# A change to a kernel

A Trainium2 kernel in raw Bass. Each change is traced through the code before it is run; then its result is given, and at the end why.

## The inputs

The reference program's inputs, by name, type and shape:

~~~text
x: float32 [4, 512, 512]
ctx_512: float32 [4, 512, 128]
L0_xattn_W0: float32 [8, 128, 64]
L0_xattn_a_self0: float32 [8, 64]
L0_xattn_a_neigh0: float32 [8, 64]
L0_xattn_b0: float32 [8, 64]
L0_xattn_W1: float32 [8, 512, 64]
L0_xattn_a_self1: float32 [8, 64]
L0_xattn_a_neigh1: float32 [8, 64]
L0_xattn_b1: float32 [8, 64]
L0_ffn_gate_w: float32 [64, 512]
L0_ffn_gate_up_proj: float32 [64, 512, 384]
L0_ffn_down_proj: float32 [64, 192, 512]
L0_ffn_shared_gate_w: float32 [384, 512]
L0_ffn_shared_up_w: float32 [384, 512]
L0_ffn_shared_down_w: float32 [512, 384]
~~~

## The kernel

This version passes the check below. Parts that the changes do not touch are left out, as marked.

~~~python
from contextlib import ExitStack
import concourse.bass as bass
import concourse.mybir as mybir
F32 = mybir.dt.float32
U32 = mybir.dt.uint32
I32 = mybir.dt.int32
F16 = mybir.dt.float16
ALU = mybir.AluOpType
ACT = mybir.ActivationFunctionType
AX_X = mybir.AxisListType.X
P = 128
B, N, D = 4, 512, 512
FIN, H, O = 128, 8, 64
T = B * N
NT = T // P
TB = N // P
KC = D // P
E, TOPK, CAP = 64, 6, 128
I = 192
# ... lines 20 to 46 left out
def allocate(nc, ctx, k):
    def sb(name, shape, dt=F32):
        return ctx.enter_context(nc.sbuf_tensor(name, shape, dt))
# ... lines 50 to 68 left out
    k.psum = [ctx.enter_context(nc.psum_tensor(f"bank{i}", [P, 512], F32)) for i in range(8)]
def main_block(nc, k, a):
    with ExitStack() as ctx:
        def sb(name, shape, dt=F32):
            return ctx.enter_context(nc.sbuf_tensor(name, shape, dt))
        def sem(name):
            return ctx.enter_context(nc.semaphore(name))
        with ExitStack() as early:
            def er(name, shape, dt=F32):
                return early.enter_context(nc.sbuf_tensor(name, shape, dt))
            gate_raw = er("gate_raw", [E, D])
            raw = er("raw", [P, 2 * SC, D])
            raw_down = er("raw_down", [P, KC, SI])
            absw0 = er("absw0", [P, H * O], F16)
            absw1 = er("absw1", [P, H, KC, O], F16)
        xnT = sb("xnT", [P, KC, T])
        top = sb("top", [P, NT, 8])
        top_ix = sb("top_ix", [P, NT, 8], U32)
        node = sb("node", [P, NT], U32)
        node2 = sb("node2", [P, NT], U32)
        sumsq = sb("sumsq", [P, NT])
        gap = sb("gap", [P, NT])
        rowstat = sb("rowstat", [P, 2])
        small = sb("small", [H, 5, O])
        bounds = sb("bounds", [H, 8])
        f = sb("f", [1, 16])
        b0t = sb("b0t", [P, KC])
        bn = sb("bn", [P, TB, 6])
        negmean = sb("negmean", [P, TB])
        shift = sb("shift", [P, 2, TB])
        digit_i = sb("digit_i", [P, SHI], I32)
        token_i = sb("token_i", [P, NT], I32)
        table = sb("table", [P, E], U32)
        token_of = sb("token_of", [P, E])
        spare = sb("spare", [P, E])
        spare2 = sb("spare2", [P, E])
        with ExitStack() as early:
            square = early.enter_context(nc.sbuf_tensor("square", [P, 2, D], F16))
        sg = sb("sg", [P, 2, N])
        shid0 = sb("shid0", [P, SC, N])
        with ExitStack() as first:
            def at(name, shape, dt=F32):
                return first.enter_context(nc.sbuf_tensor(name, shape, dt))
            w0 = at("w0", [P, H * O])
            w1 = at("w1", [P, H, KC, O])
            b1bc = at("b1bc", [P, H * O])
            ctxT = at("ctxT", [P, 2, N])
            h1T = at("h1T", [P, 2, KC, N])
            ex1 = at("ex1", [P, 2, N])
# ... lines 118 to 126 stand in the diff
            cross2 = at("cross2", [P, EG, SLO, 8], F16)
            wts = at("wts", [P, 2, TB, E])
            seltok = at("seltok", [P, 2, TB, E], F16)
            lgT = at("lgT", [E, N])
            below = at("below", [P, TB, E])
            ex = at("ex", [P, TB, E])
            topc = at("topc", [P, TB])
            esum = at("esum", [P, TB])
            rsum = at("rsum", [P, TB])
            key = at("key", [P, TB, E + 2])
            ktop = at("ktop", [P, TB, 8])
            krep = at("krep", [P, TB, E + 2])
            sel = at("sel", [P, NT, E], F16)
            seen = at("seen", [P, B, E], F16)
            part = at("part", [P, 2, E], F16)
            hi = at("hi", [P, TB, E], F16)
            lo = at("lo", [P, TB, E], F16)
            ones_hi = at("ones_hi", [P, TB, EG, SHI, 8], F16)
            ones_lo = at("ones_lo", [P, TB, SLO, E], F16)
            rest = at("rest", [P, E], F16)
            resttok = at("resttok", [P, E], F16)
            rhi = at("rhi", [P, E], F16)
            rlo = at("rlo", [P, E], F16)
            rows = at("rows", [P, 2, TB, D])
        gu_w = sb("gu_w", [P, U, KC, 2 * I])
        dn_w = sb("dn_w", [IH, U, 2, D])
        shid1 = sb("shid1", [P, SC, N])
        gxT = sb("gxT", [P, 2, KC, P])
        eg = sb("eg", [P, I])
        hid = sb("hid", [P, 2, IH])
        hidT = sb("hidT", [IH, 2, 2, P])
        gx = sb("gx", [P, GX, ROW])
        y = sb("y", [P, YB, D])
        shid = [shid0, shid1]
        nodes_in = [sem(f"nodes_in{b}") for b in range(B)]
        x_in = [sem(f"x_in{b}") for b in range(B)]
        w0_in, b0_in, small_in, w1_in, b1_in, raw_in = (sem(s) for s in ("w0_in", "b0_in", "small_in", "w1_in", "b1_in", "raw_in"))
        consts, vch, pch = sem("consts"), sem("vch"), sem("pch")
        node_ready, top_ready, ix_ready = (sem(s) for s in ("node_ready", "top_ready", "ix_ready"))
        node2_in = [sem(f"node2_in{j}") for j in range(2)]
        node_stored = [sem(f"node_stored{b}") for b in range(B)]
        feat_out = [sem(f"feat_out{t}") for t in range(TB)]
# ... lines 169 to 175 stand in the diff
        stats_ready, stats_done = sem("stats_ready"), sem("stats_done")
        var_ready, rstd_ready, xn_ready = (sem(s) for s in ("var_ready", "rstd_ready", "xn_ready"))
        rows_out = [sem(f"rows_out{j}") for j in range(2)]
        wts_out = [sem(f"wts_out{j}") for j in range(2)]
        logits, below_ready, exp_done, rsum_ready, wts_full = (
            sem(s) for s in ("logits", "below_ready", "exp_done", "rsum_ready", "wts_full"))
        sel_ready, seen_ready, pos_done, lo_ready, onehot_ready, tbl_done = (
            sem(s) for s in ("sel_ready", "seen_ready", "pos_done", "lo_ready", "onehot_ready", "tbl_done"))
        resthot_ready, resttbl_done, cross2_ready, spare_done = (
            sem(s) for s in ("resthot_ready", "resttbl_done", "cross2_ready", "spare_done"))
        cross_ready, fin_done, table_ready = (sem(s) for s in ("cross_ready", "fin_done", "table_ready"))
        sup_done, sg_ready, shid_ready, sdn_done, x3_ready = (
            sem(s) for s in ("sup_done", "sg_ready", "shid_ready", "sdn_done", "x3_ready"))
        w_in = [sem(f"ew_in{u}") for u in range(U)]
        g_in = [sem(f"eg_in{u}") for u in range(GX)]
        gT_done, gxT_ready, gu_done, eg_ready, hid_ready, hT_done, hidT_ready, dn_done, y_ready = (
            sem(s) for s in ("egT_done", "gxT_ready", "gu_done", "eg_ready", "hid_ready",
                             "hT_done", "hidT_ready", "dn_done", "y_ready"))
        zeroed, sums_clear, all_sent = sem("zeroed"), sem("sums_clear"), sem("all_sent")
        added = [sem(f"added{j}") for j in range(2)]
        sum_in = [[sem(f"sum{j}_in{b}") for b in range(B)] for j in range(2)]
        merged, total_ready, out_stored = (sem(s) for s in ("merged", "total_ready", "out_stored"))
        bank = k.psum
        L1, L2, XT = bank[1:3], bank[3:5], bank[5:7]
        LGS, RPOS, RFIN, LIST = (slice(0, 256), slice(256, 512)), slice(256, 320), slice(320, 384), slice(384, 448)
        POS, TBL, RTB, ST = bank[0], bank[7], bank[3], bank[3]
        RANKS = [(bank[0], bank[4])[b % 2][:, LGS[b % 2]] for b in range(B)]
        CS = (bank[0], bank[7])
        UP = bank[1:3]
        GT, GU, HT, DN = bank[5:7], (bank[0], bank[7]), bank[3], bank[4]
        wt = []
        for c in range(KC):
            wt.append(([gate_raw[:, :].rearrange("e (p c) -> e c p", c=KC)[:, c, :]], E, k.gateT[:, c, :]))
        for c in range(KC):
            for g in range(2):
                wt.append(([raw[:, g * SC + s, :].rearrange("q (p c) -> q c p", c=KC)[:, c, :] for s in range(SC)],
                           P, k.upT[:, c, g * SI:(g + 1) * SI]))
        for s in range(SC):
            wt.append(([raw_down[:, c, s * P:(s + 1) * P] for c in range(KC)], P, k.downT[:, s, :]))
# ... lines 215 to 217 left out
        order = [("nodes", 0), ("nodes", 1)]
        for n in range(NT):
            if n % TB == TB - 1 and n // TB + 2 < B:
                order.append(("nodes", n // TB + 2))
# ... lines 222 to 230 left out
        def first_unit(e):
            return EARLY + min(e * (units * B - EARLY - LATE) // (E - 2), units * B - EARLY - LATE)
# ... lines 233 to 239 left out
        def part_of(j, b):
            if j == 0:
                return gu_flat[:, b * TB * D:(b + 1) * TB * D].rearrange("p (t d) -> p t d", t=TB)
            return xnT[:, :, b * N:(b + 1) * N] if b < B - 1 else y[:, 0:TB, :]
        node_after = {7: 2, 11: 3}
        ahead = [2, 3, 5, 7, 8, 9, 10, 11, 12, 12, 13, 14, 15, 15, 16] + [NT] * 3
        with nc.Block() as block:
            @block.sync
            def _(sp):
                def load_nodes(b):
                    sp.dma_start(nodes[:, b * TB:(b + 1) * TB, :],
# ... lines 251 to 258 left out
                def store_feat(n):
                    b, t = n // TB, n % TB
                    sp.wait_ge(z2_ready, n + 1)
                    sp.dma_start(a[f"feat_dram{b}"].rearrange("(p t) d -> p t d", t=TB)[:, t, :], feat[:, t, :]).then_inc(feat_out[t], 16)
                def clear(n):
                    if n == 0:
                        sp.wait_ge(zeroed, 1)
                    sp.dma_start(sums[n % 2][n // 2 * 2 * P:(n // 2 + 1) * 2 * P, :].rearrange("(p t) d -> p t d", t=2),
                                 shid0[:, 0:2, :]).then_inc(sums_clear, 16)
                def load_sum(j, b):
                    sp.dma_start(part_of(j, b), sums[j][b * N:(b + 1) * N, :].rearrange("(p t) d -> p t d", t=TB)).then_inc(sum_in[j][b], 16)
                def store_out(b):
                    sp.wait_ge(total_ready, (b + 1) * TB)
                    sp.dma_start(a["out"][b * N:(b + 1) * N, :].rearrange("(p t) d -> p t d", t=TB),
                                 k.x[:, b * TB:(b + 1) * TB, :]).then_inc(out_stored, 16)
                def load_expert(e):
                    u = e % U
                    sp.dma_start(gu_w[:, u, :, :], a["gate_up"][e].rearrange("(p c) n -> p c n", c=KC)).then_inc(w_in[u], 16)
                    sp.dma_start(dn_w[:, u, :, :], a["down"][e].rearrange("(p j) n -> p j n", j=2)).then_inc(w_in[u], 16)
                load_nodes(0)
                sp.dma_start(w0[:].rearrange("f (h o) -> f h o", h=H),
                             a["W0"].rearrange("h f o -> f h o")).then_inc(w0_in, 16)
                sp.dma_start(w1[:].rearrange("p h c o -> p h (c o)"),
                             a["W1"].rearrange("h (p c) o -> p h (c o)", c=KC)).then_inc(w1_in, 16)
                load_nodes(1)
                load_x(0)
                load_nodes(2)
                load_x(1)
                sp.dma_start(gate_raw[:], a["gate_w"]).then_inc(raw_in, 16)
                sp.dma_start(raw[:, 0:SC, :], a["sh_gate"].rearrange("(s p) d -> p s d", p=P)).then_inc(raw_in, 16)
                sp.dma_start(raw[:, SC:2 * SC, :], a["sh_up"].rearrange("(s p) d -> p s d", p=P)).then_inc(raw_in, 16)
                load_nodes(3)
                load_x(2)
                sp.dma_start(raw_down[:], a["sh_down"].rearrange("(c p) s -> p c s", p=P)).then_inc(raw_in, 16)
                load_x(3)
                for j, name in enumerate(("a_self0", "a_neigh0", "a_self1", "a_neigh1", "b0")):
                    sp.dma_start(small[:, j, :], a[name]).then_inc(small_in, 16)
                store_node(0)
                store_node(1)
                for n in range(NT):
                    store_feat(n)
                    if n in node_after:
                        store_node(node_after[n])
# ... lines 302 to 308 stand in the diff
                for e in range(U, E):
                    sp.wait_ge(dn_done, e - U + 1)
                    load_expert(e)
                sp.wait_ge(added[1], 16 * in_lane[1])
                sp.wait_ge(added[0], 16 * (earlier(E - LAST)))
                sp.wait_ge(x3_ready, NT - TB)
                sp.wait_ge(y_ready, E - YB + TB)
                for b in range(B):
                    load_sum(1, b)
                sp.wait_ge(added[0], 16 * in_lane[0])
                sp.wait_ge(y_ready, E)
                for b in range(B):
                    load_sum(0, b)
                for b in range(B):
                    store_out(b)
                sp.wait_ge(out_stored, 16 * B)
            @block.gpsimd
            def _(pool):
                counted = [0]
                def count(ins):
                    counted[0] += 1
                    ins.then_inc(pch, 1)
                    pool.wait_ge(pch, counted[0])
                count(nc.gpsimd.memset(k.ident[:], 0.0))
                nc.gpsimd.affine_select(out=k.ident[:], in_=k.ident[:], compare_op=ALU.not_equal, fill=1.0,
                                        base=0, pattern=[[-1, P]], channel_multiplier=1)
                nc.gpsimd.memset(k.ones[:], 1.0)
                nc.gpsimd.memset(k.mhalf[:], -0.5).then_inc(consts, 1)
                nc.gpsimd.memset(shid0[:], 0.0).then_inc(zeroed, 1)
                nc.gpsimd.iota(digit_i[:], pattern=[[1, SHI]], base=0, channel_multiplier=0)
                nc.gpsimd.iota(token_i[:], pattern=[[N, B], [1, TB]], base=1, channel_multiplier=TB)
                nc.gpsimd.memset(k.tri[:], 1.0 / SLO)
                nc.gpsimd.memset(k.eighth[:], 1.0 / SLO)
                nc.gpsimd.memset(k.strict[:], 1.0 / SLO)
                nc.gpsimd.memset(k.upto[:], 1.0 / SLO)
                nc.gpsimd.memset(k.pick_a[:], 0.0)
                count(nc.gpsimd.memset(k.pick_z[:], 0.0))
                mid = slice((SLO - 1) * SHI, SLO * SHI)
                nc.gpsimd.tensor_copy(k.digit[:], digit_i[:])
                nc.gpsimd.tensor_copy(k.token[:], token_i[:])
                nc.gpsimd.affine_select(out=k.tri[:], in_=k.tri[:], compare_op=ALU.is_gt, fill=0.0,
                                        base=0, pattern=[[1, P]], channel_multiplier=-1)
                nc.gpsimd.affine_select(out=k.strict[:], in_=k.strict[:], compare_op=ALU.is_gt, fill=0.0,
                                        base=0, pattern=[[1, P]], channel_multiplier=-1)
                nc.gpsimd.affine_select(out=k.upto[:], in_=k.upto[:], compare_op=ALU.is_ge, fill=0.0,
                                        base=0, pattern=[[1, P]], channel_multiplier=-1)
                nc.gpsimd.memset(k.pick_a[:, mid], 1.0)
                count(nc.gpsimd.memset(k.pick_z[:, mid], 1.0))
                nc.gpsimd.affine_select(out=k.tri[:], in_=k.tri[:], compare_op=ALU.not_equal, fill=1.0 / (2 * SLO) - 0.5,
                                        base=0, pattern=[[1, P]], channel_multiplier=-1)
                nc.gpsimd.affine_select(out=k.pick_a[:, mid], in_=k.pick_a[:, mid], compare_op=ALU.is_ge, fill=0.0,
                                        base=0, pattern=[[-8, SHI]], channel_multiplier=1)
                count(nc.gpsimd.affine_select(out=k.pick_z[:, mid], in_=k.pick_z[:, mid], compare_op=ALU.is_ge, fill=0.0,
                                              base=-8 * (SHI - 1), pattern=[[8, SHI]], channel_multiplier=1))
                nc.gpsimd.affine_select(out=k.pick_a[:, mid], in_=k.pick_a[:, mid], compare_op=ALU.is_ge, fill=0.0,
                                        base=7, pattern=[[8, SHI]], channel_multiplier=-1)
                count(nc.gpsimd.affine_select(out=k.pick_z[:, mid], in_=k.pick_z[:, mid], compare_op=ALU.is_ge, fill=0.0,
                                              base=8 * (SHI - 1) + 7, pattern=[[-8, SHI]], channel_multiplier=-1))
                pool.sem_inc(consts, 1)
                def node_of_node(b):
                    pool.wait_ge(node_stored[b], 16)
                    for t in range(b * TB, (b + 1) * TB):
                        pool.indirect_dma_start(
                            node2[:, t:t + 1], None, a[f"node_dram{b}"],
                            bass.IndirectOffsetOnAxis(ap=node[:, t:t + 1], axis=0)).then_inc(node2_in[b % 2], 16)
                def pick(b):
# ... lines 375 to 386 stand in the diff
                    if b >= 2:
                        pool.wait_ge(xn_ready, (b - 1) * TB)
                    count(nc.gpsimd.tensor_tensor(k.rstd[:, here], k.rstd[:, here], k.mhalf[:, here], ALU.pow))
                    nc.gpsimd.tensor_tensor(shift[:, b % 2, :], negmean[:], k.rstd[:, here], ALU.mult).then_inc(rstd_ready, 1)
                def count_seen(b):
                    pool.wait_ge(sel_ready, b + 1)
                    if b:
                        count(nc.gpsimd.tensor_tensor(part[:, 0, :], seen[:, b, :], sel[:, b * TB, :], ALU.add))
                        count(nc.gpsimd.tensor_tensor(part[:, 0, :], part[:, 0, :], sel[:, b * TB + 1, :], ALU.add))
                    else:
                        count(nc.gpsimd.tensor_tensor(part[:, 0, :], sel[:, 0, :], sel[:, 1, :], ALU.add))
                    count(nc.gpsimd.tensor_tensor(part[:, 1, :], sel[:, b * TB + 2, :], sel[:, b * TB + 3, :], ALU.add))
                    nc.gpsimd.tensor_tensor(seen[:, b + 1, :], part[:, 0, :], part[:, 1, :], ALU.add).then_inc(seen_ready, 1)
                    pool.wait_ge(seen_ready, b + 1)
                def weigh(b):
                    pool.wait_ge(sel_ready, b + 1)
                    pool.wait_ge(exp_done, b + 1)
                    count(nc.gpsimd.tensor_tensor(ex[:], ex[:], sel[:, b * TB:(b + 1) * TB, :], ALU.mult))
                    pool.wait_ge(rsum_ready, b + 1)
                    if b >= 2:
                        pool.wait_ge(wts_out[b % 2], 16)
                    nc.gpsimd.tensor_tensor(wts[:, b % 2], ex[:],
                                            rsum[:].rearrange("p (t u) -> p t u", u=1).broadcast_to([P, TB, E]),
                                            ALU.mult).then_inc(wts_full, 1)
                    pool.wait_ge(wts_full, b + 1)
                    pool.dma_start(a["rows_dram"][b * N:(b + 1) * N, D:ROW].rearrange("(p t) r -> p t r", t=TB),
                                   wts[:, b % 2]).then_inc(wts_out[b % 2], 16)
                node_of_node(0)
                node_of_node(1)
                pick(0)
                scale(0)
                pick(1)
                node_of_node(2)
                scale(1)
                pick(2)
                node_of_node(3)
                count_seen(0)
                scale(2)
                pick(3)
                weigh(0)
# ... lines 427 to 432 left out
                def scatter(e):
# ... lines 434 to 436 left out
                    pool.indirect_dma_start(sums[lane(e)], bass.IndirectOffsetOnAxis(ap=table[:, e:e + 1], axis=0),
                                            y[:, e % YB, :], None, compute_op=ALU.add).then_inc(added[lane(e)], 16)
                def gather(e):
                    if e >= GX:
                        pool.wait_ge(y_ready, e - GX + 1)
                    pool.indirect_dma_start(gx[:, e % GX, :], None, a["rows_dram"][:, :],
                                            bass.IndirectOffsetOnAxis(ap=table[:, e:e + 1], axis=0)).then_inc(g_in[e % GX], 16)
# ... lines 444 to 460 left out
            def _(pe):
# ... lines 462 to 465 left out
                def nodes_turn(b):
                    pe.wait_ge(nodes_in[b], 16)
                    to = begin_turn(("nodes", b))
                    for t in range(TB):
                        last = nc.tensor.transpose(to[:, t * P:(t + 1) * P], nodes[:, b * TB + t, :], k.ident[:])
# ... lines 471 to 486 left out
                def first_layer(b, c):
                    m = b * KC + c
                    if c == 0:
                        pe.wait_ge(turn_sb, turn[("nodes", b)] + 1)
# ... lines 491 to 494 left out
                def second_layer(b, t):
                    n = b * TB + t
                    if n >= 2:
                        pe.wait_ge(s2_ready, n - 1)
# ... lines 499 to 505 left out
                    last.then_inc(l2_done, 1)
# ... lines 507 to 513 left out
                def turn_logits(b):
# ... lines 515 to 517 left out
                    elif b:
                        pe.wait_ge(s2_ready, NT)
# ... lines 520 to 542 left out
                def invert(b):
# ... lines 544 to 546 left out
                    for t in range(TB):
                        for g in range(EG):
                            last = nc.tensor.matmul(TBL[:, g * 64:(g + 1) * 64], ones_hi[:, t, g].rearrange("p a e -> p (a e)"),
                                                    ones_lo[:, t, :, g * 8:(g + 1) * 8],
                                                    start=(b == 0 and t == 0 and g == 0), stop=(b == B - 1 and t == TB - 1),
                                                    skip_group_check=True)
                    last.then_inc(tbl_done, 1)
                def invert_rest():
                    pe.wait_ge(resthot_ready, 1)
                    pe.wait_ge(s2_ready, NT)
# ... lines 557 to 599 left out
                for n in range(NT):
                    b, t = n // TB, n % TB
                    if b + 1 < B:
                        first_layer(b + 1, t)
                    if t == TB - 1 and b + 2 < B:
# ... lines 605 to 652 left out
                def statistics():
# ... lines 654 to 656 left out
                    for j in range(3):
                        last = nc.tensor.matmul(ST[0:1, 2 * P + j * H:2 * P + (j + 1) * H], bounds[:, j:j + 1], k.ident[0:H, 0:H],
# ... lines 659 to 699 left out
                for u in range(units * B - LATE, units * B):
                    unit(u)
            @block.scalar
            def _(act):
# ... lines 704 to 706 left out
                def copy_nodes(b):
                    if b >= 2:
                        act.wait_ge(l1_done, (b - 1) * KC)
                    evict(("nodes", b), ctxT[:, b % 2, :], lambda src: src[:])
# ... lines 711 to 717 left out
                def copy_logits(b):
                    if b:
                        act.wait_ge(logits, b)
                    if b == 2:
                        act.wait_ge(squared, NT)
                    evict(("lg", b), lgT[:], lambda src: src[0:E, :])
                def first_layer(b, c):
# ... lines 725 to 728 left out
                    if b >= 2 and c == 0:
                        act.wait_ge(l2_done, (b - 1) * TB)
# ... lines 731 to 733 left out
                def second_layer(b, t):
                    n = b * TB + t
                    act.wait_ge(s2_ready, n + 1)
                    if n >= 2:
                        act.wait_ge(z2_ready, n - 1)
                    nc.scalar.activation(ex2[:, t % 2, :], s2[:, t % 2, :], ACT.Exp)
                    if b:
                        act.wait_ge(feat_out[t], 16 * b)
                    nc.scalar.activation(feat[:, t, :], s2[:, t % 2, :], ACT.Relu).then_inc(l2_exp, 1)
                def squares(n):
                    act.wait_ge(x_in[n // TB], 16)
                    if n >= 2:
                        act.wait_ge(squared, n - 1)
                    nc.scalar.activation(square[:, n % 2, :], k.x[:, n, :], ACT.Square, accum_out=sumsq[:, n:n + 1]).then_inc(squared, 1)
# ... lines 748 to 774 left out
                act.dma_start(b1bc[:], a["b1"].rearrange("h o -> (h o)").rearrange("(u d) -> u d", u=1)
                              .broadcast_to([P, H * O])).then_inc(b1_in, 16)
# ... lines 777 to 781 left out
                for n in range(NT + 1):
                    b, t = n // TB, n % TB
                    if b + 1 < B:
# ... lines 785 to 791 left out
                    if t == TB - 1 and b + 2 < B:
# ... lines 793 to 809 left out
                    if n == 12:
                        nc.scalar.activation(nodes[:], nodes[:], ACT.Abs).then_inc(abs_nodes, 1)
# ... lines 812 to 843 left out
                act.wait_ge(squared, NT)
# ... lines 845 to 860 left out
                    nc.scalar.activation(eg[:], GU[e % 2][:, 0:I], ACT.Silu).then_inc(eg_ready, 1)
                    if e + 1 < E:
                        gx_copy(e + 1)
                    for u in range(first_unit(e), first_unit(e + 1)):
                        unit(u)
                for u in range(units * B - LATE, units * B):
                    unit(u)
            @block.vector
            def _(dve):
                chain = [0]
                def link(ins):
                    chain[0] += 1
                    ins.then_inc(vch, 1)
                    dve.wait_ge(vch, chain[0])
                def first_layer(b, c):
                    m = b * KC + c
                    dve.wait_ge(l1_exp, m + 1)
                    nc.vector.scalar_tensor_tensor(h1T[:, b % 2, c, :], ex1[:, c % 2, :], -1.0,
                                                   h1T[:, b % 2, c, :], ALU.add, ALU.min).then_inc(h1_ready, 1)
                def elu2(n):
                    t = n % TB
                    dve.wait_ge(l2_exp, n + 1)
                    nc.vector.scalar_tensor_tensor(feat[:, t, :], ex2[:, t % 2, :], -1.0, feat[:, t, :],
                                                   ALU.add, ALU.min).then_inc(z2_ready, 1)
                def largest(n):
                    if n % TB == 0:
                        dve.wait_ge(x_in[n // TB], 16)
                    nc.vector.max(top[:, n, :], k.x[:, n, :]).then_inc(top_ready, 1)
                    dve.wait_ge(top_ready, n + 1)
                    nc.vector.max_index(top_ix[:, n, :], top[:, n, :], k.x[:, n, :]).then_inc(ix_ready, 1)
                    if n % TB == TB - 1:
                        b = n // TB
                        here = slice(b * TB, (b + 1) * TB)
                        dve.wait_ge(ix_ready, n + 1)
                        nc.vector.tensor_copy(node[:, here], top_ix[:, here, 0]).then_inc(node_ready, 1)
                def second_layer(n):
                    b, t = n // TB, n % TB
                    dve.wait_ge(l2_done, n + 1)
                    if n >= 2:
                        dve.wait_ge(l2_exp, n - 1)
# ... lines 901 to 914 stand in the diff
                    here = slice(b * TB, (b + 1) * TB)
                    for t in range(TB):
                        last = nc.vector.bn_aggr(k.mv[:, b * TB + t, :], bn[:, t, :])
                    link(last)
                    if b:
                        dve.wait_ge(rstd_ready, b)
                    nc.vector.tensor_scalar(negmean[:], k.mv[:, here, 0], -1.0, None, ALU.mult)
                    nc.vector.tensor_scalar(k.rstd[:, here], k.mv[:, here, 1], EPS, None, ALU.add).then_inc(var_ready, 1)
                def sum_of_exp(b):
                    dve.wait_ge(exp_done, b + 1)
                    if b:
                        dve.wait_ge(wts_full, b)
                    nc.vector.reciprocal(rsum[:], esum[:]).then_inc(rsum_ready, 1)
                def choose(b):
                    lg = RANKS[b].rearrange("p (t e) -> p t e", t=TB)
                    mine = sel[:, b * TB:(b + 1) * TB, :]
                    dve.wait_ge(logits, b + 1)
                    link(nc.vector.tensor_reduce(topc[:], lg, AX_X, ALU.max))
                    if b:
                        sum_of_exp(b - 1)
                    nc.vector.tensor_tensor(below[:], lg, topc[:].rearrange("p (t u) -> p t u", u=1).broadcast_to([P, TB, E]),
                                            ALU.subtract).then_inc(below_ready, 1)
                    dve.wait_ge(below_ready, b + 1)
                    link(nc.vector.tensor_scalar(key[:, :, 0:E], below[:], EXP_FLOOR, None, ALU.max))
                    for t in range(TB):
                        last = nc.vector.max(ktop[:, t, :], key[:, t, :])
                    link(last)
                    for t in range(TB):
                        last = nc.vector.match_replace(krep[:, t, :], ktop[:, t, :], key[:, t, :], -1000.0)
                    link(last)
                    if b == 0:
                        link(nc.vector.tensor_scalar(mine, krep[:, :, 0:E], -500.0, None, ALU.is_lt))
                        nc.vector.tensor_scalar(rest[:], sel[:, 0, :], -1.0, 1.0, ALU.mult, ALU.add).then_inc(sel_ready, 1)
                        dve.wait_ge(sel_ready, 1)
                        nc.vector.tensor_scalar(resttok[:], rest[:], k.token[:, 0:1], None, ALU.mult)
                    else:
                        nc.vector.tensor_scalar(mine, krep[:, :, 0:E], -500.0, None, ALU.is_lt).then_inc(sel_ready, 1)
                        dve.wait_ge(sel_ready, b + 1)
                    if b >= 2:
# ... lines 954 to 986 left out
                    nc.vector.tensor_tensor(dst[:].rearrange("p g l e -> p (g l) e"), src[:].rearrange("p (x e) -> p x e", e=8),
                                            k.same_e[:].rearrange("p (u e) -> p u e", u=1).broadcast_to([P, 64, 8]),
                                            ALU.mult).then_inc(ready, 1)
                def shared_up(b, s):
                    m = b * SC + s
                    dve.wait_ge(sup_done, 2 * m + 2)
                    dve.wait_ge(sg_ready, m + 1)
                    if s == 0 and b >= 2:
                        dve.wait_ge(sdn_done, (b - 1) * TB)
                    if m == 0:
                        dve.wait_ge(sums_clear, 16 * NT)
                    nc.vector.tensor_tensor(shid[b % 2][:, s, :], UP[1][:], sg[:, m % 2, :], ALU.mult).then_inc(shid_ready, 1)
                def shared_down(t):
                    dve.wait_ge(sdn_done, t + 1)
                    if t >= NT - TB:
                        dve.wait_ge(merged, t + 1)
                    nc.vector.tensor_tensor(k.x[:, t, :], UP[t % 2][:], k.x[:, t, :], ALU.add).then_inc(x3_ready, 1)
                for c in range(KC):
                    first_layer(0, c)
                for t in range(ahead[0]):
                    largest(t)
                for n in range(NT):
                    b, t = n // TB, n % TB
                    if n >= 2:
                        elu2(n - 2)
                    if b + 1 < B:
                        first_layer(b + 1, t)
                    for j in range(ahead[n], ahead[n + 1]):
                        largest(j)
                    if n == 2 * TB - 2:
                        dve.wait_ge(consts, 2)
                        nc.vector.memset(key[:], 1.0)
                        nc.vector.tensor_reduce(k.same_e[:], k.ident[:].rearrange("p (a e) -> p e a", e=8), AX_X, ALU.add)
                    if n == 10:
                        dve.wait_ge(colsum_done, 1)
                        for j in range(2):
                            nc.vector.tensor_reduce(f[:, j:j + 1], CS[j][0:1, :], AX_X, ALU.max).then_inc(colsum_read, 1)
                    if n == 14:
                        dve.wait_ge(abs_nodes, 1)
                        nc.vector.tensor_reduce(rowstat[:, 0:1], nodes[:].rearrange("p t f -> p (t f)"),
# ... lines 1027 to 1045 stand in the diff
                split_low(1)
                split_rest()
                shared_up(0, 0)
                choose(3)
                split_high(2)
                split_low(2)
                sum_of_exp(3)
                dve.wait_ge(resttbl_done, 1)
                cross_of(cross2, RTB, cross2_ready)
                split_high(3)
                split_low(3)
                dve.wait_ge(spare_done, 1)
                nc.vector.tensor_copy(spare[:], POS[:, RFIN])
                shared_up(0, 1)
                dve.wait_ge(tbl_done, B)
                cross_of(cross, TBL, cross_ready)
                dve.wait_ge(fin_done, 1)
                link(nc.vector.scalar_tensor_tensor(spare2[:], POS[:, LIST], 0.0, spare[:], ALU.is_equal, ALU.mult))
                link(nc.vector.scalar_tensor_tensor(token_of[:], spare2[:], -1.0, POS[:, LIST], ALU.add, ALU.add))
                nc.vector.tensor_copy(table[:], token_of[:]).then_inc(table_ready, 1)
                dve.wait_ge(squared, NT)
                nc.vector.tensor_scalar(sumsq[:], sumsq[:], 1.0 / D, EPS, ALU.mult, ALU.add).then_inc(sq_ready, 1)
                dve.wait_ge(abs_small, 5)
                nc.vector.tensor_tensor(bounds[:, 0:1], bounds[:, 3:4], bounds[:, 4:5], ALU.add)
                nc.vector.tensor_tensor(bounds[:, 1:2], bounds[:, 5:6], bounds[:, 6:7], ALU.add)
                nc.vector.tensor_reduce(bounds[:, 2:3], small[:, 4, :], AX_X, ALU.max)
                link(nc.vector.tensor_tensor(gap[:], top[:, :, 0], top[:, :, 1], ALU.subtract))
                def statistics():
                    dve.wait_ge(sq_rstd, 1)
                    link(nc.vector.tensor_tensor(gap[:], gap[:], sumsq[:], ALU.mult))
                    link(nc.vector.tensor_scalar(gap[:], gap[:], -0.99, 23.7 * 6e-7, ALU.mult, ALU.add))
                    nc.vector.tensor_reduce(rowstat[:, 1:2], gap[:], AX_X, ALU.max).then_inc(stats_ready, 1)
                def judge():
                    dve.wait_ge(stats_done, 1)
                    for j in range(2):
                        nc.vector.tensor_reduce(f[:, 2 + j:3 + j], ST[0:1, j * P:(j + 1) * P], AX_X, ALU.max)
                    link(nc.vector.tensor_reduce(f[:, 4:7], ST[0:1, 2 * P:2 * P + 3 * H].rearrange("p (j h) -> p j h", h=H), AX_X, ALU.max))
                    link(nc.vector.tensor_scalar(f[:, 0:2], f[:, 0:2], 1.002 * SLO, 1e-4, ALU.mult, ALU.add))
                    link(nc.vector.tensor_tensor(f[:, 8:9], f[:, 2:3], f[:, 0:1], ALU.mult))
                    link(nc.vector.tensor_tensor(f[:, 9:10], f[:, 8:9], f[:, 6:7], ALU.add))
# ... lines 1086 to 1122 left out
                def merge(j, b):
                    dve.wait_ge(sum_in[j][b], 16)
                    for n in range(b * TB, (b + 1) * TB):
                        if j == 0 and b < B - 1:
                            dve.wait_ge(merged, n + 1)
                        elif j == 0 or b < B - 1:
# ... lines 1129 to 1131 left out
                last = B - 1
# ... lines 1133 to 1147 left out
def general_block(nc, k, a):
    with ExitStack() as ctx:
        def sb(name, shape, dt=F32):
            return ctx.enter_context(nc.sbuf_tensor(name, shape, dt))
        loaded = ctx.enter_context(nc.semaphore("g_loaded"))
        nodes_in = ctx.enter_context(nc.semaphore("g_nodes_in"))
        g_passed = ctx.enter_context(nc.semaphore("g_passed"))
        xg = sb("g_x", [P, TB, D])
        cg = sb("g_ctx", [P, TB, FIN])
# ... lines 1157 to 1162 left out
        feat = sb("g_feat", [P, TB, H * O])
        work = sb("g_work", [P, TB, N])
        attn = sb("g_attn", [P, 2, TB, H])
# ... lines 1166 to 1170 left out
        o = sb("g_o", [P, TB, H * O])
        w0 = sb("g_w0", [P, 1, H * O])
        w1 = sb("g_w1", [P, KC, H * O])
        avec = sb("g_avec", [P, 6, H * O])
# ... lines 1175 to 1189 left out
        def load_weights(sp):
            sp.dma_start(w0[:, 0, :].rearrange("f (h o) -> f h o", h=H), a["W0"].rearrange("h f o -> f h o")).then_inc(loaded, 16)
            for c in range(KC):
                sp.dma_start(w1[:, c, :].rearrange("f (h o) -> f h o", h=H),
                             a["W1"][:, c * P:(c + 1) * P, :].rearrange("h f o -> f h o")).then_inc(loaded, 16)
            for j, name in enumerate(("a_self0", "a_neigh0", "b0", "a_self1", "a_neigh1", "b1")):
                sp.dma_start(avec[:, j, :], a[name].rearrange("h o -> (h o)").rearrange("(u d) -> u d", u=1)
                             .broadcast_to([P, H * O])).then_inc(loaded, 16)
            sp.wait_ge(loaded, 16 * (1 + KC + 6))
        for engine in (nc.vector, nc.scalar, nc.tensor, nc.gpsimd, nc.sync):
# ... lines 1200 to 1206 left out
        def layer(chunks, w, at):
# ... lines 1208 to 1214 left out
            for j in range(2):
                stage(vector=each(lambda t: nc.vector.tensor_tensor(work[:, t, :], feat[:, t, :], avec[:, at + j, :], ALU.mult)))
                stage(vector=each(lambda t: nc.vector.tensor_reduce(
                    attn[:, j, t, :], work[:, t, :].rearrange("p (h o) -> p h o", h=H), AX_X, ALU.add)))
            with nc.Fori(0, H) as h:
                stage(vector=each(lambda t: nc.vector.tensor_scalar(
                    diag[:, t, :], k.ident[:], attn[:, 1, t, bass.ds(h, 1)], None, ALU.mult)))
                stage(tensor=each(lambda t: nc.tensor.matmul(bank[5][:, t * P:(t + 1) * P], k.ones[:], diag[:, t, :],
                                                             start=True, stop=True)))
                stage(vector=each(lambda t: nc.vector.tensor_scalar(
                    e[:, t, :], bank[5][:], attn[:, 0, t, bass.ds(h, 1)], None, ALU.add)))
# ... lines 1226 to 1234 left out
                def attend():
                    for t in range(TB):
                        for c in range(TB):
                            nc.tensor.matmul(bank[t][:, 0:O], pT[:, t, c * P:(c + 1) * P], feat[:, c, bass.ds(h * O, O)],
                                             start=(c == 0), stop=(c == TB - 1))
                stage(tensor=attend)
                stage(vector=each(lambda t: nc.vector.tensor_scalar(
                    o[:, t, bass.ds(h * O, O)], bank[t][:, 0:O], nmax[:, t:t + 1], None, ALU.mult)))
# ... lines 1243 to 1246 left out
        with nc.Fori(0, B) as b:
            def load(sp):
                sp.dma_start(xg[:], a["x"][bass.ds(b, 1)].rearrange("u (t p) d -> p (u t) d", p=P)).then_inc(nodes_in, 16)
                sp.dma_start(cg[:], a["ctx"][bass.ds(b * N, N), :].rearrange("(t p) f -> p t f", p=P)).then_inc(nodes_in, 16)
# ... lines 1251 to 1273 left out
            stage(vector=lambda: nc.vector.tensor_copy(k.mv[:, bass.ds(b * TB, TB), :], mv[:]))
            stage(vector=lambda: nc.vector.tensor_copy(k.rstd[:, bass.ds(b * TB, TB)], rstd[:]))
            stage(vector=lambda: nc.vector.tensor_copy(k.x[:, bass.ds(b * TB, TB), :], xg[:]))
def general_experts(nc, k, a):
    with ExitStack() as ctx:
        def sb(name, shape, dt=F32):
            return ctx.enter_context(nc.sbuf_tensor(name, shape, dt))
        w_in = ctx.enter_context(nc.semaphore("ge_w_in"))
        stored = ctx.enter_context(nc.semaphore("ge_stored"))
        g_passed = ctx.enter_context(nc.semaphore("ge_passed"))
# ... lines 1284 to 1325 left out
        for engine in (nc.vector, nc.scalar, nc.tensor, nc.gpsimd, nc.sync):
            engine.sem_inc(g_passed, 1)
        stage(vector=begin)
        with nc.Fori(0, NT) as n:
            stage(vector=lambda: nc.vector.tensor_copy(y[:], k.x[:, bass.ds(n, 1), :].rearrange("q u d -> q (u d)")))
            stage(vector=lambda: nc.vector.tensor_scalar(
                xn[:], y[:].rearrange("q (p c) -> q c p", c=KC),
                k.mv[:, bass.ds(n, 1), 0], k.rstd[:, bass.ds(n, 1)], ALU.subtract, ALU.mult))
            stage(tensor=lambda: [nc.tensor.transpose(bank[0][:, c * P:(c + 1) * P], xn[:, c, :], k.ident[:]) for c in range(KC)])
            stage(scalar=lambda: nc.scalar.activation(xt[:].rearrange("p c q -> p (c q)"), bank[0][:], ACT.Copy))
            stage(vector=lambda: nc.vector.tensor_copy(xnT[:, :, bass.ds(n * P, P)], xt[:]),
# ... lines 1337 to 1350 left out
            stage(vector=lambda: nc.vector.tensor_scalar(wts[:, bass.ds(n, 1), :].rearrange("q u e -> q (u e)"), ex[:], top[:], None, ALU.mult))
        def take(n):
            stage(scalar=lambda: nc.scalar.activation(xt[:], xnT[:, :, bass.ds(n * P, P)], ACT.Copy))
        def add_to_x(n, src):
            here = k.x[:, bass.ds(n, 1), :].rearrange("q u d -> q (u d)")
# ... lines 1356 to 1366 left out
        with nc.Fori(0, E) as e:
            def load(sp):
                sp.dma_start(gu[:], a["gate_up"][bass.ds(e, 1)].rearrange("u (p c) n -> p (u c) n", c=KC)).then_inc(w_in, 16)
                sp.dma_start(dn[:], a["down"][bass.ds(e, 1)].rearrange("u (p j) n -> p (u j) n", j=2)).then_inc(w_in, 16)
# ... lines 1371 to 1373 left out
            with nc.Fori(0, NT) as n:
                take(n)
                stage(tensor=lambda: products(bank[0][:, 0:2 * I], [(xt[:, c, :], gu[:, c, :]) for c in range(KC)]),
                      vector=lambda: nc.vector.tensor_copy(w[:], wts[:, bass.ds(n, 1), bass.ds(e, 1)].rearrange("q u v -> q (u v)")))
# ... lines 1378 to 1386 left out
        def store(sp):
            for b in range(B):
                sp.dma_start(a["out"][b * N:(b + 1) * N, :].rearrange("(t p) d -> p t d", p=P),
                             k.x[:, b * TB:(b + 1) * TB, :]).then_inc(stored, 16)
            sp.wait_ge(stored, 16 * B)
        stage(sync=store)
def build(nc, a):
    k = Kernel()
    with ExitStack() as ctx:
# ... lines 1396 to 1407 left out
def kernel(**inputs):
# ... lines 1409 to 1413 left out
    for name, short in _INS.items():
        v = _np.ascontiguousarray(inputs[name])
        if short == "ctx":
            v = v.reshape(T, FIN)
# ... lines 1418 to 1420 left out
    for b in range(B):
        a[f"node_dram{b}"] = nc.dram_tensor(f"node_dram{b}", (N, 1), U32, kind="Internal").ap()
        a[f"feat_dram{b}"] = nc.dram_tensor(f"feat_dram{b}", (N, D), F32, kind="Internal").ap()
# ... lines 1424 to 1426 left out
    return r.results[0]["out"].reshape(B, N, D)
~~~

## The check

Each version is built for the chip and then run in the instruction-level simulator with its race detector on. The run must end, and the outputs must be finite and agree with the reference within bounds. A version can fail by a data race, a semaphore race, a deadlock, NaN or inf, wrong values, a read of memory that it has not written, or a refusal by the build. The simulator fills memory that was never written with NaN and refuses most reads of bytes that still belong to an earlier tile.

## Change 1, to the kernel above

~~~diff
--- before.py
+++ after.py
@@ -118,9 +118,7 @@
             s2 = at("s2", [P, 2, H * O])
             ex2 = at("ex2", [P, 2, H * O])
             feat = at("feat", [P, TB, H * O])
-            picked = at("picked", [P, TB, H * O])
-            with ExitStack() as early:
-                nodes = early.enter_context(nc.sbuf_tensor("nodes", [P, NT, FIN], F32))
+            nodes = at("nodes", [P, NT, FIN])
             rest_hi = at("rest_hi", [P, EG, SHI, 8], F16)
             rest_lo = at("rest_lo", [P, SLO, E], F16)
             cross = at("cross", [P, EG, SLO, 8], F16)
@@ -169,7 +167,7 @@
         picked_in = [sem(f"picked_in{t}") for t in range(TB)]
         turn_done, turn_sb = sem("turn_done"), sem("turn_sb")
         l1_done, l1_exp, h1_ready = (sem(s) for s in ("l1_done", "l1_exp", "h1_ready"))
-        l2_done, s2_ready, l2_exp, z2_ready, x2_ready = (sem(s) for s in ("l2_done", "s2_ready", "l2_exp", "z2_ready", "x2_ready"))
+        l2_done, s2_ready, l2_exp, z2_ready = (sem(s) for s in ("l2_done", "s2_ready", "l2_exp", "z2_ready"))
         absw_done, colsum_done, colsum_read = (sem(s) for s in ("absw_done", "colsum_done", "colsum_read"))
         abs_small, abs_nodes, squared, sq_ready, sq_rstd = (
             sem(s) for s in ("abs_small", "abs_nodes", "squared", "sq_ready", "sq_rstd"))
@@ -302,7 +300,8 @@
                     clear(n)
                 sp.wait_ge(l2_exp, NT)
                 sp.wait_ge(z2_ready, NT)
-                sp.wait_ge(x2_ready, NT)
+                for t in range(TB):
+                    sp.wait_ge(feat_out[t], 16 * B)
                 sp.wait_ge(abs_nodes, 2)
                 for e in range(U):
                     load_expert(e)
@@ -375,12 +374,12 @@
                     pool.wait_ge(node2_in[b % 2], 16 * TB * (b // 2 + 1))
                     for t in range(TB):
                         pool.wait_ge(feat_out[t], 16 * (b + 1))
-                    if b:
-                        pool.wait_ge(x2_ready, b * TB)
+                    pool.wait_ge(squared, (b + 1) * TB)
                     for t in range(TB):
                         pool.indirect_dma_start(
-                            picked[:, t, :], None, a[f"feat_dram{b}"],
-                            bass.IndirectOffsetOnAxis(ap=node2[:, b * TB + t:b * TB + t + 1], axis=0)).then_inc(picked_in[t], 16)
+                            k.x[:, b * TB + t, :], None, a[f"feat_dram{b}"],
+                            bass.IndirectOffsetOnAxis(ap=node2[:, b * TB + t:b * TB + t + 1], axis=0),
+                            compute_op=ALU.add).then_inc(picked_in[t], 16)
                 def scale(b):
                     here = slice(b * TB, (b + 1) * TB)
                     pool.wait_ge(var_ready, b + 1)
@@ -901,14 +900,9 @@
                     else:
                         dve.wait_ge(b1_in, 16)
                     nc.vector.tensor_tensor(s2[:, t % 2, :], L2[t % 2][:], b1bc[:], ALU.add).then_inc(s2_ready, 1)
-                def add(b, tiles):
+                def measure(b, tiles):
                     for t in tiles:
-                        n = b * TB + t
                         dve.wait_ge(picked_in[t], 16 * (b + 1))
-                        dve.wait_ge(squared, n + 1)
-                        nc.vector.tensor_tensor(k.x[:, n, :], k.x[:, n, :], picked[:, t, :], ALU.add).then_inc(x2_ready, 1)
-                    for t in tiles:
-                        dve.wait_ge(x2_ready, b * TB + t + 1)
                         last = nc.vector.bn_stats(bn[:, t, :], k.x[:, b * TB + t, :])
                     link(last)
                 def scale_of(b):
@@ -1027,19 +1021,19 @@
                                                 AX_X, ALU.max).then_inc(abs_nodes, 1)
                     second_layer(n)
                     if n in (8, 12):
-                        add(n // TB - 2, range(TB))
+                        measure(n // TB - 2, range(TB))
                         scale_of(n // TB - 2)
                     if n == 14:
                         choose(0)
                 elu2(NT - 2)
-                add(2, (0, 1))
+                measure(2, (0, 1))
                 elu2(NT - 1)
-                add(2, (2, 3))
+                measure(2, (2, 3))
                 scale_of(2)
                 split_high(0)
                 choose(1)
                 split_low(0)
-                add(3, range(TB))
+                measure(3, range(TB))
                 scale_of(3)
                 choose(2)
                 split_high(1)
~~~

### Trace

1. The diff, hunk by hunk.
- Hunk 1: `picked` [P, TB, 512] is removed; `nodes` [P, 16, 128] fp32 moves from a closed `early` stack into the `first` stack.
- Hunk 2: semaphore `x2_ready` is removed.
- Hunk 3: before `load_expert`, SP's `x2_ready >= NT` becomes `feat_out[t] >= 64` for t = 0..3.
- Hunk 4: in `pick(b)`, the `x2_ready` wait becomes `squared >= (b+1)*4`; the gather writes `k.x[:, b*4+t, :]` with `compute_op=ALU.add`, incrementing `picked_in[t]`.
- Hunk 5: `add` becomes `measure`; the DVE add, its `squared` wait, and the `x2_ready` increment and wait go.
- Hunk 6: the call sites are renamed, with the same arguments.

2. Space. `picked` took 4·512·4 = 8192 bytes per partition and `nodes` takes 16·128·4 = 8192. Before, `nodes` was released at once and overlapped `rest_hi` and its followers. Now it occupies the range that `picked` held, and `rest_hi` starts where it started before. The total is unchanged.

3. Does `nodes` now alias something live? On stack allocation its bytes are shared only with tensors allocated after `first` closes, from `gu_w` on. The PE transposes in `nodes_turn` precede the layers that lead to `l2_exp >= NT`. The `Abs` and the DVE reduce are covered by `sp.wait_ge(abs_nodes, 2)`, which stays in front of `load_expert`. Earlier tensors `gate_raw` to `absw1` total 2048 + raw + raw_down + 1024 + 4096 bytes; the lines that set SC and SI are left out. The start of `nodes` moved down 8 KiB, into the place that `picked` held under the same layout, above `w0`..`feat` (w1 alone 8 KiB, h1T 16 KiB) and above `xnT` (32 KiB), `sg` and `shid0`. Overlap with `raw` is not shown by any printed line.

4. Legality of the new DMA. The Trainium skill, "DMA: Bandwidth & Descriptors", states that per-element accumulation is available only on the GpSimd software path; `pool.indirect_dma_start` is that path. Source `feat_dram` is F32 [512, 512]; each destination is one 512-element row per partition. The destination names each element once; repeated indices in `node2` repeat source rows only, which the page permits. The dtype of `k.x` is left out, but `store_out` copies it to the output from SP, which cannot cast. Nothing printed forbids the operand.

5. Who writes `k.x` batch b before the accumulate reads it? `load_x(b)`, signalled by `x_in[b]`. ACT's `squares(n)` does `act.wait_ge(x_in[n // TB], 16)` before its activation, and the pool waits `squared >= 4(b+1)`: 4, 8, 12, 16. So the load has landed and the squares n = 4b..4b+3 have read. Increments of `squared` come from one strict-FIFO engine, one per square. The call order of `squares` is left out; its own `n - 1` wait fits ascending n.

6. The same DMA page warns that an accumulating DMA beside any other access of the same bytes is unprotected. The other printed early readers of `k.x[:, n, :]` are DVE's `max` and `max_index` in `largest(n)`. Previously DVE's own wait on `ix_ready` in `largest` placed them before the add. Is the new writer ordered after them? `largest(4b+3)` waits `ix_ready >= 4b+4`, which covers all four `max_index`, then copies to `node` and increments `node_ready`. `node_of_node(b)` waits `node_stored[b] >= 16`, and `pick(b)` waits `node2_in[b % 2]` at 64, 64, 128, 128. The body of `store_node` is left out. It stores `node`, which DVE writes, so the passing version must wait for that write. A second printed chain also exists. `pick(b)` waits `feat_out[t] >= 16(b+1)`, and `store_feat(n)` waits `z2_ready >= n+1`, incremented by `elu2(n)`. For b = 0, `elu2(3)` is issued at n = 5, while `largest(3)` is in range(ahead[2]=5... corrected: range(ahead[1], ahead[2]) = 3..4, at n = 1. For b = 1, `largest(7)` is in range(7, 8) at n = 3 and `elu2(7)` at n = 9. For b = 3, `largest(15)` is in range(15, 16) at n = 13 with its explicit `ix_ready >= 16` wait, and `elu2(15)` follows the loop. The sequencer wait on `ix_ready` precedes the `elu2` increment in every case, so the reads are complete before the write.

7. Readers after the write. `measure` waits `picked_in[t] >= 16(b+1)` before `bn_stats` on tile 4b+t. Later readers (the normalisation, left out) depend on `rstd_ready`, which follows `var_ready`, which follows `link(last)` after `bn_aggr`; this covers all four tiles of the batch, since `measure(2, (0,1))` and `measure(2, (2,3))` both precede `scale_of(2)`. `shared_down` and `merge` come later on DVE than `measure(3, ...)`.

8. Semaphore counts on `picked_in[t]`. The removed `x2_ready >= b*4` wait kept gather (b, t) from being in flight with gather (b-1, t) on one semaphore. Can DVE's wait for 16 on `picked_in[0]` be met by a mix of batches 0 and 1? The pool order is `pick(0)`, `scale(0)`, `pick(1)`, ..., `scale(1)`, `pick(2)`, ..., `scale(2)`, `pick(3)`. `scale(b)` starts with `pool.wait_ge(var_ready, b + 1)`, which DVE increments only after `measure(b)` has passed all four `picked_in` waits. Each `pick(b+1)` is therefore issued after those waits have been met at 16, 32, 48. One DMA per semaphore is in flight.

9. Deadlock from the earlier `squared` wait. Before, DVE blocked on `squared >= n+1` in `add(b)`; now the pool blocks on `squared >= 4b+4` in `pick(b)`. Between `pick(b)` and the point where the old kernel needed it, the pool runs only `scale(b)` next for b = 0, 2 and `node_of_node(2)`, `scale(1)` for b = 1; `node_of_node(3)` and `count_seen(0)` follow `pick(2)`. `squared >= 12` must then arrive without `seen_ready >= 1`. The placement of `squares` in ACT's stream is left out. `copy_logits(2)` waits `squared >= NT` on ACT itself, and DVE's `add(2, (0,1))` already needed `squared >= 10` just after the loop, so the squares sit early. No printed line forms a cycle.

10. SP's changed wait. `x2_ready >= 16` protected `picked`, which no longer exists. The reuse of `feat` bytes by `gu_w` needs the `store_feat` DMAs finished: `feat_out[t] >= 64` is 4 stores × 16, issued earlier by SP itself, so it is reachable and sufficient. The dropped wait also implied DVE progress up to `add(3)`, past `choose(1)`. Expert weights may now land while `sel`, `key`, `wts` are live, but those were live after `add(3)` too (`choose(2)`, `choose(3)`), so `gu_w` and `dn_w` must lie below them; their offsets relative to `gu_w` are unchanged by step 2. It also implied `squared >= 16`; `square` shares bytes with `sg`, below `w0`, which expert loads do not touch. PE reads of `h1T` and `w1` end before `l2_exp >= 16`.

11. Values. The DMA adds the gathered fp32 row to x, the same sum the DVE formed. `sumsq`, `top` and `top_ix` still see the original x.

12. Weighing. No certain fault appears in the printed lines. The riskiest new access is the accumulating gather into `k.x`: it is closed against ACT by `pool.wait_ge(squared, (b + 1) * TB)`, against `largest` by the `feat_out` chain, and for readers by `dve.wait_ge(picked_in[t], 16 * (b + 1))`. The residual risks lie in unprinted lines around the earlier expert loads. The forecast is a pass.

Verdict before the run: it passes the check (chance of passing: 80 in 100).

### Result

The version passed the check. It also gave the right result on a Trainium2 chip.

## Why change 1 passed

A near version failed with a data race:

~~~text
RaceCondition: Single-core race (core 0)
WRITE(seltok) without proper synchronization with prior op WRITE(dn_w) that updates ew_in5 to 32, but this WRITE only waited on ew_in5 >= 0. The prior op is SDMA packets on HWDGE queue of SP (qSPDynamicHW) engines 0,1,2,3,4,5,6,7,8,9,10,11,12,13,14,15 (#66 on engine 0).
Prior Instruction I-146 :  SP DMACopy out=[dt.float32@dn_w_set+5120:[[6144, 96], [1, 1024]]] in=[dt.float32@in_down_set+491520:[[1024, 96], [1, 1024]]] queue=qSPDynamicHW mode=Copy oob_is_err=True cce_op=AluOpType.bypass single_packet=False ant_dge_precooked=True  update:S[ew_in5]+=16
[cut]
~~~

From that version to this one:

~~~diff
--- before.py
+++ after.py
@@ -119,6 +119,5 @@
             ex2 = at("ex2", [P, 2, H * O])
             feat = at("feat", [P, TB, H * O])
-            with ExitStack() as early:
-                nodes = early.enter_context(nc.sbuf_tensor("nodes", [P, NT, FIN], F32))
+            nodes = at("nodes", [P, NT, FIN])
             rest_hi = at("rest_hi", [P, EG, SHI, 8], F16)
             rest_lo = at("rest_lo", [P, SLO, E], F16)
~~~

The weak place is the SBUF layout. From the code: a closed `ExitStack` gives its bytes to later tensors, so `gu_w` and `dn_w` reuse the `first` stack, starting at `w0`.

The message gives `dn_w` a row of 6144 elements, so U = 6. Without padding, `gu_w` takes 36864 bytes and `dn_w` 24576, ending at 61440. `w0` to `feat` add up to 53248. `picked` filled the remaining 8192 bytes; now `nodes = at("nodes", [P, NT, FIN])` does, so `rest_hi` still starts at 61440. `nodes` lies under `dn_w` slots 4 and 5, and `sp.wait_ge(abs_nodes, 2)` stands before `load_expert`.

The near version released `nodes` at once, so `rest_hi` and its followers dropped 8192 bytes, into those slots. I-146 writes `dn_w_set+5120`, slot 5, bytes 57344 to 61440, and the message finds `seltok` there. The four printed waits just before `load_expert` are on `l2_exp`, `z2_ready`, `feat_out` and `abs_nodes`; they cover nothing that DVE issues after `elu2(NT - 1)`, such as `choose(1)`. The writer of `seltok` is left out; the message says it waited only on `ew_in5 >= 0`.

The accumulating gather into `k.x` holds as well. The Trainium skill, "DMA: Bandwidth & Descriptors", states that an accumulating DMA must be kept apart from other accesses to its bytes. `pool.wait_ge(squared, (b + 1) * TB)`, the `feat_out` waits and `dve.wait_ge(picked_in[t], 16 * (b + 1))` do that.

The trace in hindsight. Steps 2 and 10 decided it: 8192 bytes replace 8192, so `rest_hi` keeps its offset from `gu_w`.

Step 9: "only `scale(b)` next for b = 0, 2" is false; `node_of_node(3)` and `count_seen(0)` stand between `pick(2)` and `scale(2)`.

Step 10: "reuse of `feat` bytes by `gu_w`" is false; `feat`, bytes 45056 to 53248, lies under `dn_w` slots 2 and 3. The same wait covers it.

Step 10 inferred the end of `dn_w` from the passing kernel, U being left out; the sum shows no margin. Steps 3, 5, 7 and 9 rested on left-out lines. The run settles the `raw` overlap, the `squared` deadlock and the expert loads. Step 12 ranked the gather riskiest; the near version broke on the layout.

To carry over. When a change removes or moves an SBUF tensor inside a stack whose bytes later tensors reuse, add up the offsets again and list which still-live tensors now lie under the later DMA destinations. Check that the waits before those DMAs cover each of them.
